# A change to a kernel

A Trainium2 kernel in raw Bass. Each change is traced through the code before it is run; then its result is given, and at the end why.

## The inputs

The reference program's inputs, by name, type and shape:

~~~text
L0_attn_a_x: float32 [4, 1024, 128]
L0_attn_a_cantor_coords: float32 [256]
L0_attn_a_Wq: float32 [128, 128]
L0_attn_a_Wk: float32 [128, 128]
L0_attn_a_Wv: float32 [128, 128]
L0_attn_a_Wo: float32 [128, 128]
L0_attn_a_bo: float32 [128]
L0_attn_b_Wq: float32 [128, 128]
L0_attn_b_bq: float32 [128]
L0_attn_b_Wk: float32 [128, 128]
L0_attn_b_bk: float32 [128]
L0_attn_b_Wv: float32 [128, 128]
L0_attn_b_bv: float32 [128]
L0_attn_b_Wo: float32 [128, 128]
L0_attn_b_bo: float32 [128]
L0_ffn_gate_w: float32 [128, 8]
L0_ffn_w1: float32 [8, 128, 512]
L0_ffn_w2: float32 [8, 512, 128]
~~~

## The kernel

This version passes the check below. Parts that the changes do not touch are left out, as marked.

~~~python
from contextlib import ExitStack
import numpy as np
import concourse.bass as bass
from concourse import mybir
F32 = mybir.dt.float32
F32R = mybir.dt.float32r
BF16 = mybir.dt.bfloat16
U32 = mybir.dt.uint32
ALU = mybir.AluOpType
ACT = mybir.ActivationFunctionType
AX_X = mybir.AxisListType.X
P = 128
B, S, C = 4, 1024, 128
H, D = 16, 8
J, G = 4, 4
ROWS = P // J
TB = S // P
TT = B * TB
QB = 64
NBLK = S // QB
WIN = 64
PAD = WIN // 2
EXT_A = S + 2 * PAD
KEYS_A = 2 * QB
SPAN_A = P + 2 * PAD
NG = 8
KEYS_B = QB + NG
EXT_B = NBLK * KEYS_B
SPAN_B = 2 * KEYS_B
GLOBALS = [int(v) for v in np.linspace(0, S - 1, NG).astype(np.int64)]
E, F = 8, 512
FC = F // P
SCALE = float(D) ** -0.5
EPS = 1e-5
MASKED = -1e30
def constants():
# ... lines 37 to 52 left out
        own = same & (chan // D % G == g)
# ... lines 54 to 57 left out
    cols = np.zeros((P, 2), np.float32)
    cols[:, 1] = np.arange(P) % ROWS == 3 * D
    heads = np.zeros((P, H), np.float32)
    heads[np.arange(P), 4 * ((np.arange(P) // D) % G) + np.arange(P) // ROWS] = 1
    stack = np.zeros((P, G), np.float32)
    stack[np.arange(P), (np.arange(P) // D) % G] = 1
    sums = np.broadcast_to(np.repeat(np.eye(G), D, axis=1).reshape(1, G * ROWS), (P, G * ROWS))
    experts = np.tile(np.arange(E, dtype=np.float32), (P, 1))
    table = np.concatenate([np.eye(P, dtype=np.float32), cols, heads, stack, experts, sums], axis=1)
    return masks.astype(np.float32), picks.reshape(P, -1).astype(np.float32), np.ascontiguousarray(table.astype(np.float32))
class Token:
    def __init__(self, sem_name, amount):
        self.sem_name, self.amount, self.waited, self.value = sem_name, amount, False, None
class Queues:
    ENGINES = ("sync", "tensor", "vector", "scalar", "gpsimd")
    def __init__(self):
        self.steps = {e: [] for e in self.ENGINES}
    def add(self, engine, stage, after, amount, instruction, *operands, **options):
        token = Token(f"{engine}_{stage}", amount)
        self.steps[engine].append((instruction, operands, options, after, token))
        return token
    def play(self, nc, ctx, block):
        for steps in self.steps.values():
            for _, _, _, after, _ in steps:
                for token in after:
                    if token is not None:
                        token.waited = True
        sems, count = {}, {}
        for engine in self.ENGINES:
            for *_, token in self.steps[engine]:
                if token.waited:
                    name = token.sem_name
                    if name not in sems:
                        sems[name] = ctx.enter_context(nc.semaphore(name))
                    count[name] = count.get(name, 0) + token.amount
                    token.value = count[name]
        def run(engine):
            def body(eng):
                reached = {}
                for instruction, operands, options, after, token in self.steps[engine]:
                    for t in after:
                        if t is not None and reached.get(t.sem_name, 0) < t.value:
                            eng.wait_ge(sems[t.sem_name], t.value)
                            reached[t.sem_name] = t.value
                    ins = instruction(*operands, **options)
                    if token.waited:
                        ins.then_inc(sems[token.sem_name], token.amount)
            return body
        block.sync(run("sync"))
        block.tensor(run("tensor"))
        block.vector(run("vector"))
        block.scalar(run("scalar"))
        block.gpsimd(run("gpsimd"))
def build(nc, x_in, w_a, bo_a, w_b, b_b, b_cols_in, gate_w, w1, w2, masks_in, picks_in, table_in, out):
    Q = Queues()
    def pe(stage, after, instruction, *operands, **options):
        return Q.add("tensor", stage, after, 1, instruction, *operands, **options)
    def dve(stage, after, instruction, *operands, **options):
        return Q.add("vector", stage, after, 1, instruction, *operands, **options)
    def act(stage, after, instruction, *operands, **options):
        return Q.add("scalar", stage, after, 1, instruction, *operands, **options)
    def pool(stage, after, instruction, *operands, **options):
        return Q.add("gpsimd", stage, after, 1, instruction, *operands, **options)
    n_dma = [0]
    def dma(name, dst, src, *after):
        n_dma[0] += 1
        return Q.add("sync", f"{name}_{n_dma[0]}", after, 16, nc.sync.dma_start, dst, src)
    with ExitStack() as ctx:
        def sb(name, shape, dt=F32):
            return ctx.enter_context(nc.sbuf_tensor(name, shape, dt))
        x = sb("x", [P, TT, C])
        xn = sb("xn", [P, TB, C])
        ext = sb("ext", [P, EXT_B])
        kst = sb("kst", [P, G, EXT_B], F32R)
        qst = sb("qst", [P, G, S], F32R)
        hi = sb("hi", [P, 2, 512], F32R)
        lo = sb("lo", [P, 2, 512], F32R)
        picks = sb("picks", [P, 2, 2, G, P], F32R)
        kpl = sb("kpl", [P, S])
        v = sb("v", [P, NBLK, C])
        pt = sb("pt", [P, 2, J, G * P])
        rden = sb("rden", [P, 2, P])
        on = sb("on", [P, 2, G * P])
        mx = sb("mx", [P, J, G, TB])
        mxT = sb("mxT", [P, P], F32R)
# ... lines 143 to 145 left out
        b_cols = sb("b_cols", [P, 2])
        gate = sb("gate", [P, E])
        w1_sb = sb("w1_sb", [P, E, F])
        w2_sb = sb("w2_sb", [P, E, FC, C])
        masks = sb("masks", [P, SPAN_A + KEYS_A + SPAN_B + TB * KEYS_B + P], BF16)
        table = sb("table", [P, P + 2 + H + G + E + G * ROWS])
        power = sb("power", [P, TB])
        stats = sb("stats", [P, TB, 6])
        mv = sb("mv", [P, TB, 2])
        veps = sb("veps", [P, TB])
        rstd = sb("rstd", [P, TB])
        gq = sb("gq", [P, NG])
        gbd = sb("gbd", [P, H, NG])
        gp = sb("gp", [P, S])
        gs = sb("gs", [P, 4])
        gpT = sb("gpT", [QB, NBLK, P])
        gsel = sb("gsel", [P, H, NG])
        gout = sb("gout", [P, NG])
        xnT = sb("xnT", [P, S])
        hT = sb("hT", [P, 2, FC, 512])
        logits = sb("logits", [P, TB, E])
        top = sb("top", [P, TB, 8])
        topi = sb("topi", [P, TB, 8], U32)
        topf = sb("topf", [P, TB, 2])
        wdif = sb("wdif", [P, TB, 1])
        wexp = sb("wexp", [P, TB, 1])
        wsum = sb("wsum", [P, TB, 1])
        wtop = sb("wtop", [P, 2, TB, 1])
        hot = sb("hot", [P, 2, TB, E])
        cw = sb("cw", [P, TB, E])
        bank = [ctx.enter_context(nc.psum_tensor(f"bank{i}", [P, 512], F32)) for i in range(8)]
        freed = [[] for _ in range(8)]
        at = 0
# ... lines 179 to 183 left out
        eye = table[:, 0:P]
        no_bias, one_row = table[:, P:P + 1], table[:, P + 1:P + 2]
        at = P + 2
        table_ap = []
        for n in (H, G, E, G * ROWS):
            table_ap.append(table[:, at:at + n])
            at += n
        head_of, stack_of, iota_e, stack_sums = table_ap
        stack_sums = stack_sums.rearrange("p (g c) -> p g c", g=G)
        x_dram = x_in.rearrange("b (t p) c -> b p t c", p=P)
        out_dram = out.rearrange("b (t p) c -> b p t c", p=P)
        got_x = [dma("x", x[:, b * TB:(b + 1) * TB, :], x_dram[b]) for b in range(1)]
        got_table = dma("table", table[:], table_in)
# ... lines 197 to 204 left out
        got_gate = dma("gate", gate[:], gate_w)
        got_w1 = dma("w1", w1_sb[:], w1.rearrange("e c f -> c e f"))
        got_w2 = dma("w2", w2_sb[:], w2.rearrange("e (k f) c -> f e k c", f=P))
        got_w.append(dma("wb", w_attn[1][:], w_b.rearrange("m c e -> c m e")))
        got_bo.append(dma("bo", b_nat[:, 1, :], b_b[3:4, :].broadcast_to([P, C])))
        got_bias = dma("bv", b_nat[:, 2, :], b_b[2:3, :].broadcast_to([P, C]))
        got_cols = dma("bcols", b_cols[:], b_cols_in)
        power_set = dve("power", [], nc.vector.memset,
            power[:], -0.5)
        got_masks = dve("masks", [masks_landed], nc.vector.tensor_copy, masks[:], staged)
        got_picks = act("picks", [picks_landed], nc.scalar.copy,
            picks[:].rearrange("p m h g n -> p (m h g n)"), staged_picks)
        out_set = []
        for l in range(2):
            for g in range(G):
                last = pool("wout", [got_w[l], got_table], nc.gpsimd.tensor_scalar,
                    w_out[l][:, g, :], w_attn[l][:, 3, :], stack_of[:, g:g + 1], None, ALU.mult)
            out_set.append(last)
        x_ready = [[got_x[b]] for b in range(B)]
        def layer_norm(b):
            tiles = range(TB)
            for t in tiles:
                st = dve("bn", [*x_ready[b]], nc.vector.bn_stats,
                    stats[:, t, :], x[:, b * TB + t, :])
            for t in tiles:
                ag = dve("agg", [st], nc.vector.bn_aggr,
                    mv[:, t, :], stats[:, t, :])
            ve = dve("veps", [ag, *rstd_read], nc.vector.tensor_scalar,
                veps[:], mv[:, :, 1], EPS, None, ALU.add)
            rs = pool("rstd", [ve, power_set], nc.gpsimd.tensor_tensor,
                rstd[:], veps[:], power[:], ALU.pow)
            done = []
            for t in tiles:
                done.append(dve("norm", [rs, *xn_read], nc.vector.tensor_scalar,
                    xn[:, t, :], x[:, b * TB + t, :], mv[:, t, 0:1], rstd[:, t:t + 1], ALU.subtract, ALU.mult))
            rstd_read[:] = [done[-1]]
            return done
        rstd_read, xn_read = [], []
        def transposed(normed, dst_of, *dst_free):
            copies = []
            for c in range(TB // 4):
                bk = 6 + c % 2
                for t in range(4 * c, 4 * c + 4):
                    tr = pe("xT", [normed[t], got_table, *freed[bk]], nc.tensor.transpose,
                        bank[bk][:, (t % 4) * P:(t % 4 + 1) * P], xn[:, t, :], eye)
                copies.append(act("xT", [tr, *dst_free], nc.scalar.copy,
                    dst_of(c), bank[bk][:].rearrange("p (n q) -> p n q", q=QB)))
                freed[bk] = [copies[-1]]
            xn_read[:] = [tr]
            return copies
        last_use = {"ext": [], "kst": [], "qst": [], "v": [], "on": [[], []], "mxT": [], "xnT": [], "pt": [[got_masks], [got_picks]],
                    "rden": [[], []], "hT": [[], []], "kpl": [], "hi": [[], []]}
        def attention(l, b):
            keys, ext_n, span = ((KEYS_A, EXT_A, SPAN_A), (KEYS_B, EXT_B, SPAN_B))[l]
            step = (QB, KEYS_B)[l]
            normed = layer_norm(b)
            if l == 0:
                body = lambda c: ext[:, PAD + 512 * c:PAD + 512 * c + 512].rearrange("p (n q) -> p n q", q=QB)
            else:
                body = lambda c: ext[:, 0:EXT_B].rearrange("p (n k) -> p n k", k=KEYS_B)[:, 8 * c:8 * c + 8, 0:QB]
# ... lines 265 to 280 left out
            chunks += [(1, at, min(512, ext_n - at), ext[:, at:min(at + 512, ext_n)]) for at in range(0, ext_n, 512)]
            def plain(i):
                m, at, n, view = chunks[i]
                bk, r = 4 + i % 2, i % 2
# ... lines 285 to 293 left out
                return ld
            def spread(i, split):
                m, at, n, _ = chunks[i]
                r, dst = i % 2, (qst, kst)[m]
# ... lines 298 to 340 left out
            for t in range(TB):
                for gp2 in range(G // 2):
# ... lines 343 to 364 left out
            neg = dve("neg", [tr, *last_use["mxT"]], nc.vector.tensor_scalar,
                mxT[:], bank[7][:, 0:P], -1.0, None, ALU.mult)
            freed[7] = [neg]
            rows = [dma("mrow", qst[j * ROWS + 3 * D:j * ROWS + 3 * D + 1, :, :].rearrange("o g s -> o (g s)")
                        .rearrange("o (r q) -> o r q", q=P).bitcast(F32), mxT[32 * j:32 * j + 32, :].bitcast(F32),
                        neg, mm)
                    for j in range(J)]
            last_use["mxT"] = rows
            biased = pool("bo", [*normed, got_bo[l]], nc.gpsimd.tensor_tensor,
                          x[:, b * TB:(b + 1) * TB, :], x[:, b * TB:(b + 1) * TB, :],
                          b_nat[:, l:l + 1, :].broadcast_to([P, TB, C]), ALU.add)
            def numerators(t):
                r2 = t % 2
                mask = mask_ap["a_exp"] if l == 0 else mask_ap["b_exp"][:, t * KEYS_B:(t + 1) * KEYS_B]
# ... lines 379 to 400 left out
                return exps
            def values(t, exps):
                r2 = t % 2
                nb, db = 4 + 2 * r2, 5 + 2 * r2
                num, den = bank[nb], bank[db]
                for j in range(J):
                    c = slice(j * ROWS, (j + 1) * ROWS)
                    for g in range(G):
                        mm = pe("den", [exps[j], got_table, *freed[db]], nc.tensor.matmul,
                                den[c, 0:P], stack_sums[0:keys, g, :], pt[0:keys, r2, j, g * P:(g + 1) * P],
                                start=g == 0, stop=g == G - 1, skip_group_check=True, tile_position=(0, c.start))
                rc = dve("rden", [mm], nc.vector.reciprocal, rden[:, r2, :], den[:, 0:P])
                freed[db] = [rc]
                for h in range(2):
                    for j in range(J):
                        c = slice(j * ROWS, (j + 1) * ROWS)
                        pcol = pt[0:keys, r2, j, :].rearrange("p (g b q) -> p g b q", g=G, b=2)[:, :, h, :]
                        ncol = num[c, :].rearrange("p (g b q) -> p g b q", g=G, b=2)[:, :, h, :]
                        mm = pe("pv", [v_set, *freed[nb]], nc.tensor.matmul,
                                ncol, v[0:keys, 2 * t + h, c], pcol, start=h == 0, stop=h == 1,
                                skip_group_check=True, tile_position=(0, c.start))
                last_use["pt"][r2] = [mm]
                on_set = dve("on", [mm, rc, *last_use["on"][r2]], nc.vector.tensor_tensor,
                             on[:, r2, :].rearrange("p (g q) -> p g q", g=G),
                             num[:].rearrange("p (g q) -> p g q", g=G),
                             rden[:, r2:r2 + 1, :].broadcast_to([P, G, P]), ALU.mult)
                freed[nb] = [on_set]
                for i, pos in enumerate(GLOBALS if l else []):
                    if pos // P == t:
                        on_set = dve("gput", [on_set, *g_done], nc.vector.tensor_copy,
                                     on[:, r2, :].rearrange("p (g q) -> p g q", g=G)[:, :, pos % P],
                                     gout[:, i:i + 1].broadcast_to([P, G]))
                return mm, on_set
            def output(t, on_set):
                r2 = t % 2
                nb = 4 + 2 * r2
                for g in range(G):
                    wo = pe("wo", [on_set, out_set[l]], nc.tensor.matmul,
                            bank[nb][:, 0:C], on[:, r2, g * P:(g + 1) * P], w_out[l][:, g, :], start=g == 0,
                            stop=g == G - 1)
                last_use["on"][r2] = [wo]
                rs = dve("resid", [wo, biased], nc.vector.tensor_tensor,
                         x[:, b * TB + t, :], x[:, b * TB + t, :], bank[nb][:, 0:C], ALU.add)
                freed[nb] = [rs]
                return rs
# ... lines 446 to 455 left out
        def global_queries(b, ext_full, v_set):
            for c in range(S // 512):
                bk = 4 + c % 2
                src = ext[:, 0:EXT_B].rearrange("p (n k) -> p n k", k=KEYS_B)[:, 8 * c:8 * c + 8, 0:QB]
                mm = pe("gk", [*freed[bk]], nc.tensor.matmul,
                    bank[bk][:], w_attn[1][:, 1, :], src, start=True, stop=True)
                kp = act("gk", [mm, got_cols], nc.scalar.activation,
                    kpl[:, 512 * c:512 * c + 512], bank[bk][:], ACT.Identity, bias=b_cols[:, 1:2])
                freed[bk] = [kp]
            mm = pe("gq", [*freed[6]], nc.tensor.matmul,
                bank[6][:, 0:NG], w_attn[1][:, 0, :], ext[:, QB:KEYS_B], start=True, stop=True)
            gqd = dve("gq", [mm, got_cols], nc.vector.tensor_scalar,
# ... lines 468 to 473 left out
            for c in range(2):
                mm = pe("gs", [bd, kp, *freed[c]], nc.tensor.matmul,
                    bank[c][:], gbd2, kpl[:, 512 * c:512 * c + 512], start=True, stop=True)
                g1 = dve("gmax", [mm], nc.vector.reduce_max,
                    gs[:, c:c + 1], bank[c][:], AX_X)
            g2 = dve("gmax", [g1], nc.vector.tensor_tensor,
                gs[:, 2:3], gs[:, 0:1], gs[:, 1:2], ALU.max)
# ... lines 481 to 495 left out
                    tr = pe("gT", [g6, *freed[c]], nc.tensor.transpose,
                        bank[c][0:QB, i * P:(i + 1) * P], gp[:, n * QB:(n + 1) * QB], eye)
# ... lines 498 to 506 left out
            freed[6] = [sl]
            return [dve("gout", [sl], nc.vector.reduce_sum,
                gout[:], gsel[:].rearrange("p h n -> p n h"), AX_X)]
        def ffn(b, last):
            normed = layer_norm(b)
            xT = transposed(normed, lambda c: xnT[:, 512 * c:512 * c + 512].rearrange("p (n q) -> p n q", q=QB),
                            *last_use["xnT"])
            for t in range(TB):
                mm = pe("gate", [*xT, got_gate, *freed[7]], nc.tensor.matmul,
                    bank[7][:, t * E:(t + 1) * E], xnT[:, t * P:(t + 1) * P], gate[:], start=t == 0,
                    stop=t == TB - 1, skip_group_check=True)
            lg = dve("gate", [mm], nc.vector.tensor_copy,
                logits[:], bank[7][:, 0:TB * E] .rearrange("p (t n) -> p t n", t=TB))
            freed[7] = [lg]
            for t in range(TB):
                tp = dve("top", [lg], nc.vector.max,
                    top[:, t, :], logits[:, t, :])
            for t in range(TB):
                ti = dve("topi", [tp], nc.vector.max_index,
                    topi[:, t, :], top[:, t, :], logits[:, t, :])
            tf = dve("topf", [ti], nc.vector.tensor_copy,
                topf[:], topi[:, :, 0:2])
            wd = dve("wdif", [ti], nc.vector.tensor_tensor,
                wdif[:], top[:, :, 1:2], top[:, :, 0:1], ALU.subtract)
            we = act("wexp", [wd], nc.scalar.activation,
                wexp[:], wdif[:], ACT.Exp)
            ws = dve("wsum", [we], nc.vector.tensor_scalar,
                wsum[:], wexp[:], 1.0, None, ALU.add)
            wa = dve("wtop", [ws], nc.vector.reciprocal,
                wtop[:, 0], wsum[:])
            wb = dve("wtop", [wa], nc.vector.tensor_tensor,
                wtop[:, 1], wexp[:], wtop[:, 0], ALU.mult)
            iota3 = iota_e.rearrange("p (o n) -> p o n", o=1).broadcast_to([P, TB, E])
            for i in range(2):
                ho = dve("hot", [tf], nc.vector.tensor_tensor,
                    hot[:, i], iota3, topf[:, :, i:i + 1].broadcast_to([P, TB, E]), ALU.is_equal)
            for i in range(2):
                hw = dve("hotw", [ho, wb], nc.vector.tensor_tensor,
                    hot[:, i], hot[:, i], wtop[:, i].broadcast_to([P, TB, E]), ALU.mult)
            cwd = dve("cw", [hw], nc.vector.tensor_tensor,
                cw[:], hot[:, 0], hot[:, 1], ALU.add)
            n = 0
            pending = None
            def second(c, ex, r, gelu):
                bk = 4 + r
                for k in range(FC):
                    for i in range(4):
                        mm = pe("w2", [gelu[k], got_w2, *freed[bk]], nc.tensor.matmul,
                            bank[bk][:, i * C:(i + 1) * C], hT[:, r, k, i * P:(i + 1) * P], w2_sb[:, ex, k, :],
                            start=k == 0 and i == 0, stop=k == FC - 1, skip_group_check=True)
                last_use["hT"][r] = [mm]
                for i in range(4):
                    t = 4 * c + i
                    rs = dve("moe", [mm, cwd, moe_prev.get(t)], nc.vector.scalar_tensor_tensor,
                        out=x[:, b * TB + t, :], in0=bank[bk][:, i * C:(i + 1) * C], scalar=cw[:, t, ex:ex + 1],
                        in1=x[:, b * TB + t, :], op0=ALU.mult, op1=ALU.add)
                    moe_prev[t] = rs
                freed[bk] = [rs]
                return rs
            moe_prev = {}
            for c in range(S // 512):
                for ex in range(E):
                    r = n % 2
                    gelu = []
                    for k in range(FC):
                        bk = k
                        mm = pe("w1", [got_w1, *xT, *freed[bk]], nc.tensor.matmul,
                            bank[bk][:], w1_sb[:, ex, k * P:(k + 1) * P], xnT[:, 512 * c:512 * c + 512],
                            start=True, stop=True)
                        ge = act("gelu", [mm, *last_use["hT"][r]], nc.scalar.activation,
                            hT[:, r, k, :], bank[bk][:], ACT.Gelu)
                        freed[bk] = [ge]
                        gelu.append(ge)
                    if pending:
                        second(*pending)
                    pending = (c, ex, r, gelu)
                    n += 1
            rs = second(*pending)
            last_use["xnT"] = [mm]
            x_ready[b] = [rs]
            if last:
                stores.append(dma("store", out_dram[b], x[:, b * TB:(b + 1) * TB, :], rs))
        stores = []
        for l in range(2):
            for b in range(B):
                attention(l, b)
                ffn(b, l == 1)
        Q.add("sync", "end", stores, 1, nc.sync.drain)
        block = ctx.enter_context(nc.Block())
        Q.play(nc, ctx, block)
def kernel(**inputs):
    import concourse.bacc as bacc
    from concourse.bass_utils import run_bass_kernel_spmd
    a = {k: np.asarray(v) for k, v in inputs.items()}
    def heads(w):
        return w.reshape(*w.shape[:-1], G, J, D).swapaxes(-3, -2).reshape(w.shape)
    masks, picks, table = constants()
    pa, pb = "L0_attn_a_", "L0_attn_b_"
    b_cols = np.stack([heads(a[pb + n]) for n in ("bq", "bk")], axis=1)
# ... lines 606 to 621 left out
    for name, arr in arrays.items():
        arrays[name] = np.ascontiguousarray(arr)
        args.append(nc.dram_tensor(name, arr.shape, mybir.dt.from_np(arr.dtype), kind="ExternalInput").ap())
    args.append(nc.dram_tensor("out", (B, S, C), F32, kind="ExternalOutput").ap())
# ... lines 626 to 628 left out
~~~

## The check

Each version is built for the chip and then run in the instruction-level simulator with its race detector on. The run must end, and the outputs must be finite and agree with the reference within bounds. A version can fail by a data race, a semaphore race, a deadlock, NaN or inf, wrong values, a read of memory that it has not written, or a refusal by the build. The simulator fills memory that was never written with NaN and refuses most reads of bytes that still belong to an earlier tile.

## Change 1, to the kernel above

~~~diff
--- before.py
+++ after.py
@@ -6,6 +6,7 @@
 F32R = mybir.dt.float32r
 BF16 = mybir.dt.bfloat16
 U32 = mybir.dt.uint32
+I32 = mybir.dt.int32
 ALU = mybir.AluOpType
 ACT = mybir.ActivationFunctionType
 AX_X = mybir.AxisListType.X
@@ -30,6 +31,12 @@
 GLOBALS = [int(v) for v in np.linspace(0, S - 1, NG).astype(np.int64)]
 E, F = 8, 512
 FC = F // P
+U = 2
+UT = TT // U
+TOP = 2
+ST = UT * TOP + E - 1
+LOT = 3
+assert ST % LOT == 0
 SCALE = float(D) ** -0.5
 EPS = 1e-5
 MASKED = -1e30
@@ -62,8 +69,11 @@
     stack = np.zeros((P, G), np.float32)
     stack[np.arange(P), (np.arange(P) // D) % G] = 1
     sums = np.broadcast_to(np.repeat(np.eye(G), D, axis=1).reshape(1, G * ROWS), (P, G * ROWS))
+    before = (np.arange(P)[:, None] < np.arange(P)[None, :]).astype(np.float32)
+    slot_tiles = np.tile(np.arange(ST, dtype=np.float32), (P, 1))
     experts = np.tile(np.arange(E, dtype=np.float32), (P, 1))
-    table = np.concatenate([np.eye(P, dtype=np.float32), cols, heads, stack, experts, sums], axis=1)
+    table = np.concatenate([np.eye(P, dtype=np.float32), cols, heads, stack, experts, sums, before, slot_tiles],
+                           axis=1)
     return masks.astype(np.float32), picks.reshape(P, -1).astype(np.float32), np.ascontiguousarray(table.astype(np.float32))
 class Token:
     def __init__(self, sem_name, amount):
@@ -95,10 +105,14 @@
             def body(eng):
                 reached = {}
                 for instruction, operands, options, after, token in self.steps[engine]:
+                    need = {}
                     for t in after:
-                        if t is not None and reached.get(t.sem_name, 0) < t.value:
-                            eng.wait_ge(sems[t.sem_name], t.value)
-                            reached[t.sem_name] = t.value
+                        if t is not None:
+                            need[t.sem_name] = max(need.get(t.sem_name, 0), t.value)
+                    for name, value in need.items():
+                        if reached.get(name, 0) < value:
+                            eng.wait_ge(sems[name], value)
+                            reached[name] = value
                     ins = instruction(*operands, **options)
                     if token.waited:
                         ins.then_inc(sems[token.sem_name], token.amount)
@@ -133,7 +147,6 @@
         hi = sb("hi", [P, 2, 512], F32R)
         lo = sb("lo", [P, 2, 512], F32R)
         picks = sb("picks", [P, 2, 2, G, P], F32R)
-        kpl = sb("kpl", [P, S])
         v = sb("v", [P, NBLK, C])
         pt = sb("pt", [P, 2, J, G * P])
         rden = sb("rden", [P, 2, P])
@@ -148,7 +161,7 @@
         w1_sb = sb("w1_sb", [P, E, F])
         w2_sb = sb("w2_sb", [P, E, FC, C])
         masks = sb("masks", [P, SPAN_A + KEYS_A + SPAN_B + TB * KEYS_B + P], BF16)
-        table = sb("table", [P, P + 2 + H + G + E + G * ROWS])
+        table = sb("table", [P, P + 2 + H + G + E + G * ROWS + P + ST])
         power = sb("power", [P, TB])
         stats = sb("stats", [P, TB, 6])
         mv = sb("mv", [P, TB, 2])
@@ -161,18 +174,39 @@
         gpT = sb("gpT", [QB, NBLK, P])
         gsel = sb("gsel", [P, H, NG])
         gout = sb("gout", [P, NG])
-        xnT = sb("xnT", [P, S])
-        hT = sb("hT", [P, 2, FC, 512])
-        logits = sb("logits", [P, TB, E])
-        top = sb("top", [P, TB, 8])
-        topi = sb("topi", [P, TB, 8], U32)
-        topf = sb("topf", [P, TB, 2])
-        wdif = sb("wdif", [P, TB, 1])
-        wexp = sb("wexp", [P, TB, 1])
-        wsum = sb("wsum", [P, TB, 1])
-        wtop = sb("wtop", [P, 2, TB, 1])
-        hot = sb("hot", [P, 2, TB, E])
-        cw = sb("cw", [P, TB, E])
+        fxn = sb("fxn", [P, UT, C])
+        gT = sb("gT", [P, 2, 512])
+        logits = sb("logits", [P, UT, E])
+        top = sb("top", [P, UT, 8])
+        topi = sb("topi", [P, UT, 8], U32)
+        topf = sb("topf", [P, UT, TOP])
+        wdif = sb("wdif", [P, UT, 1])
+        wexp = sb("wexp", [P, UT, 1])
+        wsum = sb("wsum", [P, UT, 1])
+        wtop = sb("wtop", [P, U, TOP, UT, 1])
+        hot = sb("hot", [P, TOP, UT, E])
+        both = sb("both", [P, UT, E])
+        whole = sb("whole", [P, UT, E])
+        upto = sb("upto", [P, UT, E])
+        rank = sb("rank", [P, UT, E])
+        ones = sb("ones", [P, P])
+        n_int = sb("n_int", [P, 2, E], U32)
+        n_flt = sb("n_flt", [P, 3, E])
+        hit = sb("hit", [P, UT, E])
+        slot_f = sb("slot_f", [P, TOP, UT])
+        slot = sb("slot", [P, U, TOP, UT], U32)
+        passed = sb("passed", [1, ST, E])
+        owner_f = sb("owner_f", [1, 2, ST])
+        owner = sb("owner", [1, U, ST], I32)
+        xs = sb("xs", [P, 2, LOT, C])
+        xsT = sb("xsT", [P, 2, P])
+        w1_own = sb("w1_own", [P, 2, F])
+        w2_own = sb("w2_own", [P, 2, F])
+        hidT = sb("hidT", [P, 2, F])
+        ys = sb("ys", [P, 2, LOT, C])
+        got = sb("got", [P, 4, TOP, C])
+        xs_dram = [nc.dram_tensor(f"xs_dram{u}", (ST * P, C), F32, kind="Internal").ap() for u in range(U)]
+        ys_dram = [nc.dram_tensor(f"ys_dram{u}", (ST * P, C), F32, kind="Internal").ap() for u in range(U)]
         bank = [ctx.enter_context(nc.psum_tensor(f"bank{i}", [P, 512], F32)) for i in range(8)]
         freed = [[] for _ in range(8)]
         at = 0
@@ -185,10 +219,10 @@
         no_bias, one_row = table[:, P:P + 1], table[:, P + 1:P + 2]
         at = P + 2
         table_ap = []
-        for n in (H, G, E, G * ROWS):
+        for n in (H, G, E, G * ROWS, P, ST):
             table_ap.append(table[:, at:at + n])
             at += n
-        head_of, stack_of, iota_e, stack_sums = table_ap
+        head_of, stack_of, iota_e, stack_sums, before, iota_s = table_ap
         stack_sums = stack_sums.rearrange("p (g c) -> p g c", g=G)
         x_dram = x_in.rearrange("b (t p) c -> b p t c", p=P)
         out_dram = out.rearrange("b (t p) c -> b p t c", p=P)
@@ -209,6 +243,14 @@
         got_bo.append(dma("bo", b_nat[:, 1, :], b_b[3:4, :].broadcast_to([P, C])))
         got_bias = dma("bv", b_nat[:, 2, :], b_b[2:3, :].broadcast_to([P, C]))
         got_cols = dma("bcols", b_cols[:], b_cols_in)
+        ones_set = dve("ones", [], nc.vector.memset,
+            ones[:], 1.0)
+        zeros = hidT[:].rearrange("p r f -> p (r f)")
+        zero_src = dve("zero", [], nc.vector.memset, zeros, 0.0)
+        slots_of = [xs_dram[u].rearrange("(p n) c -> p (n c)", p=P) for u in range(U)]
+        zeroed = [[Q.add("sync", f"zeroed{u}", [zero_src], 16, nc.sync.dma_start,
+                         slots_of[u][:, at:min(at + 2 * F, ST * C)], zeros[:, 0:min(2 * F, ST * C - at)])
+                   for at in range(0, ST * C, 2 * F)] for u in range(U)]
         power_set = dve("power", [], nc.vector.memset,
             power[:], -0.5)
         got_masks = dve("masks", [masks_landed], nc.vector.tensor_copy, masks[:], staged)
@@ -221,22 +263,19 @@
                     w_out[l][:, g, :], w_attn[l][:, 3, :], stack_of[:, g:g + 1], None, ALU.mult)
             out_set.append(last)
         x_ready = [[got_x[b]] for b in range(B)]
-        def layer_norm(b):
+        def layer_norm(b, to, to_free):
             tiles = range(TB)
             for t in tiles:
-                st = dve("bn", [*x_ready[b]], nc.vector.bn_stats,
-                    stats[:, t, :], x[:, b * TB + t, :])
+                st = dve("bn", [*x_ready[b]], nc.vector.bn_stats, stats[:, t, :], x[:, b * TB + t, :])
             for t in tiles:
-                ag = dve("agg", [st], nc.vector.bn_aggr,
-                    mv[:, t, :], stats[:, t, :])
-            ve = dve("veps", [ag, *rstd_read], nc.vector.tensor_scalar,
-                veps[:], mv[:, :, 1], EPS, None, ALU.add)
-            rs = pool("rstd", [ve, power_set], nc.gpsimd.tensor_tensor,
-                rstd[:], veps[:], power[:], ALU.pow)
+                ag = dve("agg", [st], nc.vector.bn_aggr, mv[:, t, :], stats[:, t, :])
+            ve = dve("veps", [ag, *rstd_read], nc.vector.tensor_scalar, veps[:], mv[:, :, 1], EPS, None, ALU.add)
+            rs = pool("rstd", [ve, power_set], nc.gpsimd.tensor_tensor, rstd[:], veps[:], power[:], ALU.pow)
             done = []
             for t in tiles:
-                done.append(dve("norm", [rs, *xn_read], nc.vector.tensor_scalar,
-                    xn[:, t, :], x[:, b * TB + t, :], mv[:, t, 0:1], rstd[:, t:t + 1], ALU.subtract, ALU.mult))
+                done.append(dve("norm", [rs, *to_free], nc.vector.tensor_scalar,
+                                to[:, t, :], x[:, b * TB + t, :], mv[:, t, 0:1], rstd[:, t:t + 1], ALU.subtract,
+                                ALU.mult))
             rstd_read[:] = [done[-1]]
             return done
         rstd_read, xn_read = [], []
@@ -253,11 +292,15 @@
             xn_read[:] = [tr]
             return copies
         last_use = {"ext": [], "kst": [], "qst": [], "v": [], "on": [[], []], "mxT": [], "xnT": [], "pt": [[got_masks], [got_picks]],
-                    "rden": [[], []], "hT": [[], []], "kpl": [], "hi": [[], []]}
-        def attention(l, b):
+                    "rden": [[], []], "hT": [[], []], "hi": [[], []],
+                    "fxn": [], "gT": [[], []], "w1_own": [[], []], "w2_own": [[], []], "wexp": [], "slot": [[], []], "owner": [[], []], "xs": [[], []],
+                    "xsT": [[], []], "hidT": [zeroed[0] + zeroed[1]] * 2, "ys": [[], []], "got": [[], [], [], []]}
+        def attention(l, b, in_background=None):
             keys, ext_n, span = ((KEYS_A, EXT_A, SPAN_A), (KEYS_B, EXT_B, SPAN_B))[l]
             step = (QB, KEYS_B)[l]
-            normed = layer_norm(b)
+            normed = layer_norm(b, xn, xn_read)
+            if in_background:
+                in_background()
             if l == 0:
                 body = lambda c: ext[:, PAD + 512 * c:PAD + 512 * c + 512].rearrange("p (n q) -> p n q", q=QB)
             else:
@@ -339,6 +382,9 @@
             g_done = global_queries(b, ext_full, v_set) if l else []
             mask = mask_ap[("a_max", "b_max")[l]]
             for t in range(TB):
+                for _ in range(UT // TB):
+                    if background:
+                        background.pop(0)()
                 for gp2 in range(G // 2):
                     for j in range(J):
                         bk = j + 4 * gp2
@@ -365,9 +411,8 @@
             neg = dve("neg", [tr, *last_use["mxT"]], nc.vector.tensor_scalar,
                 mxT[:], bank[7][:, 0:P], -1.0, None, ALU.mult)
             freed[7] = [neg]
-            rows = [dma("mrow", qst[j * ROWS + 3 * D:j * ROWS + 3 * D + 1, :, :].rearrange("o g s -> o (g s)")
-                        .rearrange("o (r q) -> o r q", q=P).bitcast(F32), mxT[32 * j:32 * j + 32, :].bitcast(F32),
-                        neg, mm)
+            rows = [Q.add("sync", "mrow", [neg, mm], 16, nc.sync.dma_start, qst[j * ROWS + 3 * D:j * ROWS + 3 * D + 1, :, :].rearrange("o g s -> o (g s)")
+                        .rearrange("o (r q) -> o r q", q=P).bitcast(F32), mxT[32 * j:32 * j + 32, :].bitcast(F32))
                     for j in range(J)]
             last_use["mxT"] = rows
             biased = pool("bo", [*normed, got_bo[l]], nc.gpsimd.tensor_tensor,
@@ -460,7 +505,7 @@
                 mm = pe("gk", [*freed[bk]], nc.tensor.matmul,
                     bank[bk][:], w_attn[1][:, 1, :], src, start=True, stop=True)
                 kp = act("gk", [mm, got_cols], nc.scalar.activation,
-                    kpl[:, 512 * c:512 * c + 512], bank[bk][:], ACT.Identity, bias=b_cols[:, 1:2])
+                    gp[:, 512 * c:512 * c + 512], bank[bk][:], ACT.Identity, bias=b_cols[:, 1:2])
                 freed[bk] = [kp]
             mm = pe("gq", [*freed[6]], nc.tensor.matmul,
                 bank[6][:, 0:NG], w_attn[1][:, 0, :], ext[:, QB:KEYS_B], start=True, stop=True)
@@ -473,7 +518,7 @@
             gbd2 = gbd[:].rearrange("p h n -> p (h n)")
             for c in range(2):
                 mm = pe("gs", [bd, kp, *freed[c]], nc.tensor.matmul,
-                    bank[c][:], gbd2, kpl[:, 512 * c:512 * c + 512], start=True, stop=True)
+                    bank[c][:], gbd2, gp[:, 512 * c:512 * c + 512], start=True, stop=True)
                 g1 = dve("gmax", [mm], nc.vector.reduce_max,
                     gs[:, c:c + 1], bank[c][:], AX_X)
             g2 = dve("gmax", [g1], nc.vector.tensor_tensor,
@@ -507,90 +552,206 @@
             freed[6] = [sl]
             return [dve("gout", [sl], nc.vector.reduce_sum,
                 gout[:], gsel[:].rearrange("p h n -> p n h"), AX_X)]
-        def ffn(b, last):
-            normed = layer_norm(b)
-            xT = transposed(normed, lambda c: xnT[:, 512 * c:512 * c + 512].rearrange("p (n q) -> p n q", q=QB),
-                            *last_use["xnT"])
-            for t in range(TB):
-                mm = pe("gate", [*xT, got_gate, *freed[7]], nc.tensor.matmul,
-                    bank[7][:, t * E:(t + 1) * E], xnT[:, t * P:(t + 1) * P], gate[:], start=t == 0,
-                    stop=t == TB - 1, skip_group_check=True)
+        def route(l, u):
+            batches = range(u * B // U, (u + 1) * B // U)
+            normed = []
+            for n, b in enumerate(batches):
+                normed += layer_norm(b, fxn[:, n * TB:(n + 1) * TB, :], last_use["fxn"])
+            for c in range(UT // 4):
+                bk, r = 6 + c % 2, c % 2
+                for t in range(4 * c, 4 * c + 4):
+                    tr = pe("gT", [normed[t], *freed[bk]], nc.tensor.transpose,
+                            bank[bk][:, (t % 4) * P:(t % 4 + 1) * P], fxn[:, t, :], eye)
+                cp = act("gT", [tr, *last_use["gT"][r]], nc.scalar.copy, gT[:, r, :], bank[bk][:])
+                freed[bk] = [cp]
+                for t in range(4 * c, 4 * c + 4):
+                    mm = pe("gate", [cp, got_gate, *freed[5]], nc.tensor.matmul,
+                            bank[5][:, t * E:(t + 1) * E], gT[:, r, (t % 4) * P:(t % 4 + 1) * P], gate[:],
+                            start=t == 0, stop=t == UT - 1, skip_group_check=True)
+                last_use["gT"][r] = [mm]
             lg = dve("gate", [mm], nc.vector.tensor_copy,
-                logits[:], bank[7][:, 0:TB * E] .rearrange("p (t n) -> p t n", t=TB))
-            freed[7] = [lg]
-            for t in range(TB):
-                tp = dve("top", [lg], nc.vector.max,
-                    top[:, t, :], logits[:, t, :])
-            for t in range(TB):
-                ti = dve("topi", [tp], nc.vector.max_index,
-                    topi[:, t, :], top[:, t, :], logits[:, t, :])
-            tf = dve("topf", [ti], nc.vector.tensor_copy,
-                topf[:], topi[:, :, 0:2])
-            wd = dve("wdif", [ti], nc.vector.tensor_tensor,
-                wdif[:], top[:, :, 1:2], top[:, :, 0:1], ALU.subtract)
-            we = act("wexp", [wd], nc.scalar.activation,
-                wexp[:], wdif[:], ACT.Exp)
-            ws = dve("wsum", [we], nc.vector.tensor_scalar,
-                wsum[:], wexp[:], 1.0, None, ALU.add)
-            wa = dve("wtop", [ws], nc.vector.reciprocal,
-                wtop[:, 0], wsum[:])
-            wb = dve("wtop", [wa], nc.vector.tensor_tensor,
-                wtop[:, 1], wexp[:], wtop[:, 0], ALU.mult)
-            iota3 = iota_e.rearrange("p (o n) -> p o n", o=1).broadcast_to([P, TB, E])
-            for i in range(2):
-                ho = dve("hot", [tf], nc.vector.tensor_tensor,
-                    hot[:, i], iota3, topf[:, :, i:i + 1].broadcast_to([P, TB, E]), ALU.is_equal)
-            for i in range(2):
-                hw = dve("hotw", [ho, wb], nc.vector.tensor_tensor,
-                    hot[:, i], hot[:, i], wtop[:, i].broadcast_to([P, TB, E]), ALU.mult)
-            cwd = dve("cw", [hw], nc.vector.tensor_tensor,
-                cw[:], hot[:, 0], hot[:, 1], ALU.add)
-            n = 0
-            pending = None
-            def second(c, ex, r, gelu):
-                bk = 4 + r
+                     logits[:], bank[5][:, 0:UT * E].rearrange("p (t n) -> p t n", t=UT))
+            freed[5] = [lg]
+            for t in range(UT):
+                tp = dve("top", [lg], nc.vector.max, top[:, t, :], logits[:, t, :])
+            for t in range(UT):
+                ti = dve("topi", [tp], nc.vector.max_index, topi[:, t, :], top[:, t, :], logits[:, t, :])
+            tf = dve("topf", [ti], nc.vector.tensor_copy, topf[:], topi[:, :, 0:TOP])
+            wd = dve("wdif", [ti, *last_use["wexp"]], nc.vector.tensor_tensor,
+                     wdif[:], top[:, :, 1:2], top[:, :, 0:1], ALU.subtract)
+            we = act("wexp", [wd], nc.scalar.activation, wexp[:], wdif[:], ACT.Exp)
+            iota3 = iota_e.rearrange("p (o n) -> p o n", o=1).broadcast_to([P, UT, E])
+            for i in range(TOP):
+                ho = dve("hot", [tf, got_table], nc.vector.tensor_tensor,
+                         hot[:, i], iota3, topf[:, :, i:i + 1].broadcast_to([P, UT, E]), ALU.is_equal)
+            bo = dve("both", [ho], nc.vector.tensor_tensor, both[:], hot[:, 0], hot[:, 1], ALU.add)
+            ws = dve("wsum", [we], nc.vector.tensor_scalar, wsum[:], wexp[:], 1.0, None, ALU.add)
+            wa = dve("wtop", [ws], nc.vector.reciprocal, wtop[:, u, 0], wsum[:])
+            wb = dve("wtop", [wa], nc.vector.tensor_tensor, wtop[:, u, 1], wexp[:], wtop[:, u, 0], ALU.mult)
+            last_use["wexp"] = [wb]
+            flat = both[:].rearrange("p t n -> p (t n)")
+            pe("rank", [bo, *freed[4]], nc.tensor.matmul, bank[4][:, 0:UT * E], before, flat, start=True, stop=True)
+            mm = pe("rank", [ones_set, *freed[5]], nc.tensor.matmul,
+                    bank[5][:, 0:UT * E], ones[:], flat, start=True, stop=True)
+            wh = dve("whole", [mm], nc.vector.tensor_copy, whole[:].rearrange("p t n -> p (t n)"), bank[5][:, 0:UT * E])
+            freed[5] = [wh]
+            for n in range(E):
+                up = dve("upto", [wh], nc.vector.tensor_tensor_scan,
+                         upto[:, :, n], ones[:, 0:UT], whole[:, :, n], 0.0, ALU.mult, ALU.add)
+            r1 = dve("rank", [up], nc.vector.tensor_tensor, rank[:], upto[:], whole[:], ALU.subtract)
+            r2 = dve("rank", [r1], nc.vector.tensor_tensor,
+                     rank[:], rank[:], bank[4][:, 0:UT * E].rearrange("p (t n) -> p t n", t=UT), ALU.add)
+            freed[4] = [r2]
+            n1 = dve("tiles", [up], nc.vector.tensor_scalar, n_int[:, 0], upto[:, UT - 1, :], P - 1.0, None, ALU.add)
+            n2 = dve("tiles", [n1], nc.vector.tensor_scalar,
+                     n_int[:, 1], n_int[:, 0], P.bit_length() - 1, None, ALU.logical_shift_right)
+            n3 = dve("tiles", [n2], nc.vector.tensor_copy, n_flt[:, 0], n_int[:, 1])
+            n4 = dve("tiles", [n3], nc.vector.tensor_tensor_scan,
+                     n_flt[:, 1], ones[:, 0:E], n_flt[:, 0], 0.0, ALU.mult, ALU.add)
+            n5 = dve("tiles", [n4], nc.vector.tensor_tensor, n_flt[:, 2], n_flt[:, 1], n_flt[:, 0], ALU.subtract)
+            r3 = dve("rank", [r2, n5], nc.vector.scalar_tensor_tensor,
+                     out=rank[:], in0=n_flt[:, 2:3, :].broadcast_to([P, UT, E]), scalar=float(P), in1=rank[:],
+                     op0=ALU.mult, op1=ALU.add)
+            sl = None
+            for i in range(TOP):
+                hi_ = dve("slot", [r3, sl], nc.vector.tensor_tensor, hit[:], hot[:, i], rank[:], ALU.mult)
+                sl = dve("slot", [hi_], nc.vector.reduce_sum, slot_f[:, i, :], hit[:], AX_X)
+            placed = dve("placed", [sl, *last_use["slot"][u]], nc.vector.tensor_copy, slot[:, u], slot_f[:])
+            o1 = dve("owner", [n4], nc.vector.tensor_tensor,
+                     passed[:], iota_s[0:1, :].rearrange("p (s o) -> p s o", o=1).broadcast_to([1, ST, E]),
+                     n_flt[0:1, 1:2, :].broadcast_to([1, ST, E]), ALU.is_ge)
+            o2 = dve("owner", [o1], nc.vector.reduce_sum, owner_f[:, 0, :], passed[:], AX_X)
+            o3 = dve("owner", [o2], nc.vector.tensor_scalar,
+                     owner_f[:, 1, :], owner_f[:, 0, :], E - 1.0, float(F), ALU.min, ALU.mult)
+            owned = dve("owner", [o3, *last_use["owner"][u]], nc.vector.tensor_copy, owner[:, u, :], owner_f[:, 1, :])
+            routed[u] = (normed, placed, owned)
+            last_use["fxn"] = [mm]
+        def scatter(l, u):
+            normed, placed, _ = routed[u]
+            scattered[u] = []
+            for t in range(UT):
+                for i in range(TOP):
+                    scattered[u].append(Q.add(
+                        "gpsimd", f"scatter{l}{u}", [normed[-1], placed, *zeroed[u], *xs_read[u]], 16,
+                        nc.gpsimd.indirect_dma_start, xs_dram[u],
+                        bass.IndirectOffsetOnAxis(slot[:, u, i, t:t + 1], 0), fxn[:, t, :], None))
+            last_use["fxn"] = scattered[u]
+        def experts(l, u):
+            owned = routed[u][2]
+            xs_tiles = xs_dram[u].rearrange("(n p) c -> p n c", p=P)
+            ys_tiles = ys_dram[u].rearrange("(n p) c -> p n c", p=P)
+            w1_flat = w1_sb[:].rearrange("c e f -> c (e f)")
+            w2_flat = w2_sb[:].rearrange("f e k c -> f (e k c)")
+            loaded, turned, hidden, weights = {}, {}, {}, {}
+            def load(n):
+                loaded[n] = Q.add("sync", f"xs{n % 2}", [*scattered[u], *last_use["xs"][n % 2]], 16,
+                                  nc.sync.dma_start, xs[:, n % 2, :, :], xs_tiles[:, n * LOT:(n + 1) * LOT, :])
+            def turn(n):
+                if n % LOT == 0:
+                    load(n // LOT)
+                lot, r = n // LOT, n % 2
+                tr = pe("xsT", [loaded[lot], *freed[r]], nc.tensor.transpose,
+                        bank[r][:, 0:P], xs[:, lot % 2, n % LOT, :], eye)
+                last_use["xs"][lot % 2] = [tr]
+                turned[n] = act("xsT", [tr, *last_use["xsT"][r]], nc.scalar.copy, xsT[:, r, :], bank[r][:, 0:P])
+                freed[r] = [turned[n]]
+            def own_weights(n, which, own, table, landed):
+                r = n % 2
+                def copy(to):
+                    offset = nc.vector.value_load(owner[0:1, u, n:n + 1], min_val=0, max_val=(E - 1) * F)
+                    return nc.vector.tensor_copy(to, table[:, bass.DynSlice(offset, F)])
+                weights[which, n] = dve(which, [owned, landed, *last_use[which][r]], copy, own[:, r, :])
+                last_use["owner"][u] = [weights[which, n]]
+            def first(n):
+                r = n % 2
                 for k in range(FC):
-                    for i in range(4):
-                        mm = pe("w2", [gelu[k], got_w2, *freed[bk]], nc.tensor.matmul,
-                            bank[bk][:, i * C:(i + 1) * C], hT[:, r, k, i * P:(i + 1) * P], w2_sb[:, ex, k, :],
-                            start=k == 0 and i == 0, stop=k == FC - 1, skip_group_check=True)
-                last_use["hT"][r] = [mm]
-                for i in range(4):
-                    t = 4 * c + i
-                    rs = dve("moe", [mm, cwd, moe_prev.get(t)], nc.vector.scalar_tensor_tensor,
-                        out=x[:, b * TB + t, :], in0=bank[bk][:, i * C:(i + 1) * C], scalar=cw[:, t, ex:ex + 1],
-                        in1=x[:, b * TB + t, :], op0=ALU.mult, op1=ALU.add)
-                    moe_prev[t] = rs
-                freed[bk] = [rs]
-                return rs
-            moe_prev = {}
-            for c in range(S // 512):
-                for ex in range(E):
-                    r = n % 2
-                    gelu = []
-                    for k in range(FC):
-                        bk = k
-                        mm = pe("w1", [got_w1, *xT, *freed[bk]], nc.tensor.matmul,
-                            bank[bk][:], w1_sb[:, ex, k * P:(k + 1) * P], xnT[:, 512 * c:512 * c + 512],
-                            start=True, stop=True)
-                        ge = act("gelu", [mm, *last_use["hT"][r]], nc.scalar.activation,
-                            hT[:, r, k, :], bank[bk][:], ACT.Gelu)
-                        freed[bk] = [ge]
-                        gelu.append(ge)
-                    if pending:
-                        second(*pending)
-                    pending = (c, ex, r, gelu)
-                    n += 1
-            rs = second(*pending)
-            last_use["xnT"] = [mm]
-            x_ready[b] = [rs]
-            if last:
-                stores.append(dma("store", out_dram[b], x[:, b * TB:(b + 1) * TB, :], rs))
+                    mm = pe("first", [turned[n], weights["w1_own", n], *freed[2 + r]], nc.tensor.matmul,
+                            bank[2 + r][:, k * P:(k + 1) * P], w1_own[:, r, k * P:(k + 1) * P], xsT[:, r, :],
+                            start=k == 0, stop=k == FC - 1, skip_group_check=True)
+                last_use["w1_own"][r] = [mm]
+                last_use["xsT"][r] = [mm]
+                hidden[n] = act("gelu", [mm, *last_use["hidT"][r]], nc.scalar.activation,
+                                hidT[:, r, :], bank[2 + r][:], ACT.Gelu)
+                freed[2 + r] = [hidden[n]]
+            def second(n):
+                lot, r = n // LOT, n % 2
+                for k in range(FC):
+                    mm = pe("second", [hidden[n], weights["w2_own", n], *freed[4 + r]], nc.tensor.matmul,
+                            bank[4 + r][:, 0:C], hidT[:, r, k * P:(k + 1) * P], w2_own[:, r, k * C:(k + 1) * C],
+                            start=k == 0, stop=k == FC - 1)
+                last_use["w2_own"][r] = [mm]
+                last_use["hidT"][r] = [mm]
+                yd = dve("ys", [mm, *last_use["ys"][lot % 2]], nc.vector.tensor_copy,
+                         ys[:, lot % 2, n % LOT, :], bank[4 + r][:, 0:C])
+                freed[4 + r] = [yd]
+                if n % LOT == LOT - 1:
+                    st = Q.add("sync", f"ys{lot % 2}", [yd, *ys_read[u]], 16, nc.sync.dma_start,
+                               ys_tiles[:, lot * LOT:(lot + 1) * LOT, :], ys[:, lot % 2, :, :])
+                    last_use["ys"][lot % 2] = [st]
+                    stored[u].append(st)
+            stored[u] = []
+            for n in range(ST + 2):
+                if n % 2 == 1 and background:
+                    background.pop(0)()
+                if n < ST:
+                    turn(n)
+                    own_weights(n, "w1_own", w1_own, w1_flat, got_w1)
+                if 0 <= n - 1 < ST:
+                    own_weights(n - 1, "w2_own", w2_own, w2_flat, got_w2)
+                    first(n - 1)
+                if 0 <= n - 2 < ST:
+                    second(n - 2)
+            xs_read[u] = list(loaded.values())
+        def combine(l, u):
+            fetched = {}
+            def fetch(t):
+                r = t % 4
+                fetched[t] = [Q.add("gpsimd", f"got{r}", [*stored[u], *last_use["got"][r]], 16,
+                                    nc.gpsimd.indirect_dma_start, got[:, r, i, :], None, ys_dram[u],
+                                    bass.IndirectOffsetOnAxis(slot[:, u, i, t:t + 1], 0)) for i in range(TOP)]
+                last_use["slot"][u] = ys_read[u] = fetched[t]
+            def step(t):
+                for ahead in range(t, min(t + 3, UT)) if t == 0 else range(t + 2, min(t + 3, UT)):
+                    fetch(ahead)
+                at, prev = u * UT + t, None
+                for i in range(TOP):
+                    prev = dve("moe", [*fetched[t], prev], nc.vector.scalar_tensor_tensor,
+                               out=x[:, at, :], in0=got[:, t % 4, i, :], scalar=wtop[:, u, i, t],
+                               in1=x[:, at, :], op0=ALU.mult, op1=ALU.add)
+                last_use["got"][t % 4] = [prev]
+                x_ready[at // TB] = [prev]
+                if l == 1 and t % 4 == 3:
+                    b, tb = at // TB, at % TB
+                    stores.append(Q.add("sync", "store", [prev], 16, nc.sync.dma_start,
+                                        out_dram[b][:, tb - 3:tb + 1, :], x[:, at - 3:at + 1, :]))
+            background.extend([lambda t=t: step(t) for t in range(UT)])
+        background = []
+        routed, scattered, stored = {}, {}, {}
+        xs_read, ys_read = {u: [] for u in range(U)}, {u: [] for u in range(U)}
         stores = []
-        for l in range(2):
-            for b in range(B):
-                attention(l, b)
-                ffn(b, l == 1)
+        attention(0, 0)
+        attention(0, 1)
+        route(0, 0)
+        attention(0, 2, lambda: scatter(0, 0))
+        experts(0, 0)
+        combine(0, 0)
+        attention(0, 3)
+        route(0, 1)
+        attention(1, 0, lambda: scatter(0, 1))
+        experts(0, 1)
+        combine(0, 1)
+        attention(1, 1)
+        route(1, 0)
+        attention(1, 2, lambda: scatter(1, 0))
+        attention(1, 3)
+        route(1, 1)
+        scatter(1, 1)
+        experts(1, 0)
+        combine(1, 0)
+        experts(1, 1)
+        combine(1, 1)
+        while background:
+            background.pop(0)()
         Q.add("sync", "end", stores, 1, nc.sync.drain)
         block = ctx.enter_context(nc.Block())
         Q.play(nc, ctx, block)
~~~

### Trace

1. The diff, in order.
   - Constants: U=2, UT=32/2=16, TOP=2, ST=16*2+8-1=39, LOT=3, and 39%3=0. The table gains `before` (128 columns) and `slot_tiles` (39).
   - `play` folds the waits of one step to a maximum per semaphore.
   - `kpl` is dropped and `gp` takes its place in `global_queries`.
   - The old FFN buffers go. New ones are `fxn`, `gT`, routing tensors, `xs`, `xsT`, `w1_own`, `w2_own`, `hidT`, `ys`, `got`, and DRAM `xs_dram0/1`, `ys_dram0/1`.
   - `hidT` serves as a zero source for `zeroed{u}`.
   - `layer_norm` takes a destination. `mrow` DMAs share one semaphore.
   - `ffn` becomes `route` (banks 4-7), `scatter`, `experts` (banks 0-5) and `combine`, with background steps.

2. Space, in bytes per partition.
   - Attention buffers from `x` through `mxT`, without `kpl`: 107008.
   - Lines 143 to 145 are left out. The uses printed suggest two `w_attn` of 2048, two `w_out` of 2048 and `b_nat` of 1536, so 9728.
   - w1 and w2 32768, masks 2336, b_cols and gate 40, `power` through `gout` 13744, table 453*4=1812. Running sum 167436.
   - New buffers: fxn 8192, gT 4096, routing and small tensors 8624, xs 3072, xsT 1024, w1_own, w2_own and hidT 12288, ys 3072, got 4096. Sum 44464.
   - Total 211900, against about 208 KiB (the Trainium skill's SBUF page: 224 KiB less 16 KiB scratch). It fits by about 1 KiB. Rounding of small tensors costs some of that, and the omitted lines leave a residue of doubt.

3. Does `gp` as key store collide with its later use? `gs` matmuls read `gp`; `g1` waits the last of them, and `g2` waits `g1`. The later writers of `gp` are in lines left out, but softmax values need the maximum. For the next batch, the `gk` copy waits its own PE `mm`, issued after the previous `gT` transposes; the Trainium skill's TensorE page says matmuls complete in program order. That closes the printed part.

4. Shared DMA semaphores: can a partial sum meet a wait?
   - `zeroed{u}`: columns 0, 1024, 2048, 3072, 4096 (last 896 wide), five DMAs, total 80. `scatter` and the first `gelu` take the whole list, so the fold waits for 80.
   - `scatter{l}{u}`: 16*2=32 DMAs, total 512. `load` and the next `fxn` writer take the whole list: 512.
   - `xs0`: lots 0, 2, ..., 12. Lot 2 waits the transpose of lot 0, which itself waited 16, so increments form a chain. `xs1` likewise.
   - `ys0`: the store of lot 2 needs `yd`, which needed the store of lot 0.
   - `got{r}`: two gathers together, and both are in `[*fetched[t], prev]`. `fetch(4)` is emitted at step 2 and waits step 0's `moe`.
   - `mrow`: four DMAs per batch. `neg` waits all of the previous four before new ones start. The consumer in `numerators` is partly left out; a wait there on only one of the first three rows would be unsafe, which the printed lines do not show.
   - The DMA page's rule that only the full count means landed is therefore met by the maximum.

5. Can a queue order deadlock? Each `after` list holds tokens already added, and background closures add their steps when popped. The emission order is therefore a valid serial order. Background: `combine(0,0)` adds 16 and `attention(0,3)` pops 2*8=16; the same for `combine(0,1)` and `attention(1,1)`. `experts(1,1)` has odd n from 1 to 39, twenty pops for sixteen steps. The closing loop drains the final sixteen. Before `route(1,0)` nothing is left over.

6. Routing values.
   - `before[k,m]` is k<m, so bank 4 holds the count ahead within a tile. The ones matmul gives whole-tile counts, and the scan with `ALU.mult, ALU.add` gives running sums. `upto - whole` is exclusive.
   - `(count+127)>>7` gives tiles per expert, and `P.bit_length()-1` is 7. The operand is U32 and the vector skill page treats shifts as raw bits, so the integer immediate suits.
   - `n5` is the exclusive tile start; slot = start*128+rank. At most 39 tiles are used, so indices stay below 4992.
   - `passed` counts experts whose end is at or below the tile; `min 7` then `*512` gives at most 3584, and 3584+512=4096 matches `w1_flat`.

7. PSUM in `route`: bank 5 gets 16 groups of 8 columns, start only at t=0. By the PSUM page, one clearing of bits lets later disjoint columns overwrite. `lg` reads, then `freed[5] = [lg]` guards the ones matmul. In `rank`, `r2` follows `wh`, which waited the later matmul, so bank 4 is complete. `first` writes four 128-column pieces of bank 2+r under the same pattern, and `gelu` waits the last.

8. `experts` by hand.
   - n=0: `load(0)`, transpose to bank 0, copy to xsT[0], w1_own[0].
   - n=1: tile 1 in r=1; w2_own[0]; first(0) in bank 2.
   - n=2: `turn(2)` copies to xsT[0] after first(0) (`last_use["xsT"]`); first(1); second(0) in bank 4.
   - n=20: lot 6, `turn(20)` uses slice 2; second(18) fills slice 0 of ys[0].
   - n=40: second(38), slice 2 of lot 12, stores.
   - `value_load` runs behind the wait on `owned`, and the next `owned` waits the last weight copy.

9. Are all memory bytes written before reads? `xs_dram` is zeroed over 128*4992 elements, so padding rows are finite. All 13 lots of `ys_dram` are stored before gathers, which wait `*stored[u]`. `hidT` is cleared before its DMA reads.

10. Overwrites between layers: `ys_read[u] = fetched[t]` keeps only t=15 (got3). Gathers 12 to 14 were waited for by DVE `moe` steps issued before the new `yd`, which the store waits. `placed` on DVE is protected the same way. `scatter(1,u)` waits `xs_read[u]`. `wexp` is guarded by `last_use["wexp"]`, and `wtop`, `slot` and `owner` are split by u.

11. Is `x` safe in `moe`? It writes batches whose `resid` results DVE already waited for through `x_ready` in `route`. Attention running alongside touches other batches: `attention(0,3)` against batches 0 and 1. The printed readers are ordered.

12. Scatters of one unit write one DRAM tensor with no order among them. Slots are distinct by construction, since each (token, choice) has its own rank, so no byte is written twice. A checker that took each as covering the whole tensor would object; nothing printed shows that.

13. Weighing: no fault follows from the printed lines. The riskiest new access is the gather from `ys_dram` and its reuse, closed by `[*stored[u], *last_use["got"][r]]` and `[yd, *ys_read[u]]`. Residual risks are the narrow space margin, the unseen `mrow` consumer, and the race detector's view of the scatters. The forecast is a pass.

Verdict before the run: it passes the check (chance of passing: 69 in 100).

### Result

The version passed the check.

## Why change 1 passed

A near version failed with a data race:

~~~text
RaceCondition: Single-core race (core 0)
WRITE(w2_own) without proper synchronization with prior op WRITE(w2_own) which is DVE instruction #516, but this WRITE is only synchronized with DVE instructions through #515.
Prior Instruction I-11368 : DVE TensorCopy out=[dt.float32@w2_own_set:[[1024, 128], [1, 512]]] in=[dt.float32@w2_sb_set:R[DVE_tmp_11371][[4096, 128], [1, 512]]]  update:S[vector_w2_own]++1
Current Instruction I-11425 : DVE TensorCopy out=[dt.float32@w2_own_set:[[1024, 128], [1, 512]]] in=[dt.float32@w2_sb_set:R[DVE_tmp_11428][[4096, 128], [1, 512]]]  update:S[vector_w2_own]++1
  Fi
~~~

From that version to this one (the hunks that bear on the fault; one other is left out):

~~~diff
--- before.py
+++ after.py
@@ -656,16 +656,15 @@
                 turned[n] = act("xsT", [tr, *last_use["xsT"][r]], nc.scalar.copy, xsT[:, r, :], bank[r][:, 0:P])
                 freed[r] = [turned[n]]
-            def fetch_weights(n):
+            def own_weights(n, which, own, table, landed):
                 r = n % 2
-                def copy(to, table):
+                def copy(to):
                     offset = nc.vector.value_load(owner[0:1, u, n:n + 1], min_val=0, max_val=(E - 1) * F)
                     return nc.vector.tensor_copy(to, table[:, bass.DynSlice(offset, F)])
-                weights[n] = [dve("w1_own", [owned, got_w1, *last_use["w1_own"][r]], copy, w1_own[:, r, :], w1_flat),
-                              dve("w2_own", [got_w2, *last_use["w2_own"][r]], copy, w2_own[:, r, :], w2_flat)]
-                last_use["owner"][u] = [weights[n][1]]
+                weights[which, n] = dve(which, [owned, landed, *last_use[which][r]], copy, own[:, r, :])
+                last_use["owner"][u] = [weights[which, n]]
             def first(n):
                 r = n % 2
                 for k in range(FC):
-                    mm = pe("first", [turned[n], weights[n][0], *freed[2 + r]], nc.tensor.matmul,
+                    mm = pe("first", [turned[n], weights["w1_own", n], *freed[2 + r]], nc.tensor.matmul,
                             bank[2 + r][:, k * P:(k + 1) * P], w1_own[:, r, k * P:(k + 1) * P], xsT[:, r, :],
                             start=k == 0, stop=k == FC - 1, skip_group_check=True)
@@ -697,6 +696,7 @@
                 if n < ST:
                     turn(n)
-                    fetch_weights(n)
+                    own_weights(n, "w1_own", w1_own, w1_flat, got_w1)
                 if 0 <= n - 1 < ST:
+                    own_weights(n - 1, "w2_own", w2_own, w2_flat, got_w2)
                     first(n - 1)
                 if 0 <= n - 2 < ST:
~~~

The place most easily broken is reuse of the two halves of `w2_own`. `last_use["w2_own"][r]` is a Python list read when the copy is emitted, so it protects only against a `second` emitted earlier.

At trip n the order here is `turn(n)`, the w1 copy for n, `own_weights(n - 1, "w2_own", ...)`, `first(n - 1)`, `second(n - 2)`. The w2 copy for tile n-1 therefore finds the last matmul of `second(n - 3)`, same half, emitted one trip before. That matmul waited the half's previous copy, so both the old read and the old write are ordered.

The near version emitted both copies in `fetch_weights(n)`, ahead of `second(n - 2)`. Its w2 copy found `second(n - 4)`; nothing ordered it against the copy for n-2 or the matmuls still to read that copy. The message names this: WRITE `w2_own` against the prior WRITE, #516, synchronized only through #515. Likely #515 is the w1 copy of the same tile, covered because the next w1 copy waits `first(n - 2)`, emitted a trip earlier.

The deciding rule comes from the code: a dependency list holds only uses already emitted. The message confirms it.

On a chip. No chip run of this version is shown, and a pass in the simulator leaves that open.

The trace in hindsight. The forecast was right. Step 8 traced the right loop and placed `w2_own[0]` at n=1, but closed reuse only for `xsT` and `owner`; it never asked what `last_use["w2_own"]` holds when the copy is emitted, the point the near version fails on. The recounts hold: 211900 bytes, 80 for `zeroed`, 512 for `scatter`, twenty pops. The result settles, for the simulator and build, the space margin, the unseen `mrow` consumer and the scatters. Step 2 partly, step 3 for later uses of `gp`, step 4 for `mrow`, and step 11 for how attention sets `x_ready` rested on left-out lines.

To carry over. When a copy into a two-slot buffer moves within a software-pipelined loop, check for each slot that the last reader of the old contents is emitted before the copy that takes its dependency from a "last use" record.
